# A change to a kernel

A Trainium2 kernel in raw Bass. Each change is traced through the code before it is run; then its result is given, and at the end why.

## The inputs

From the reference program:

~~~python
kernel_name = 'mk_cond_seq_d4_seqx_r8_f69d2c'
~~~

The reference program's inputs, by name, type and shape:

~~~text
x: float32 [64, 32, 128]
condB_safetyscore: float32 [64]
itok_B_6_14: int32 [64]
itok_B_0_7: int32 [64]
condB_theta: float32 [64]
condB_phi: float32 [64]
L0_cond_U: float32 [128, 32]
L0_cond_V: float32 [128, 32]
L0_cond_safety_bias: float32 [128]
L0_cond_gate_w1: float32 [32, 128]
L0_cond_gate_b1: float32 [32]
L0_cond_gate_w2: float32 [1, 32]
L0_cond_gate_b2: float32 [1]
L0_cond_resp_w: float32 [128, 32]
L0_cond_resp_b: float32 [128]
L1_cond_ln_g: float32 [128]
L1_cond_ln_b: float32 [128]
L1_cond_subj_emb: float32 [32, 64]
L1_cond_hyp_w1: float32 [64, 128]
L1_cond_hyp_b1: float32 [128]
L1_cond_hyp_w2: float32 [128, 128]
L1_cond_hyp_b2: float32 [128]
L1_cond_sty_w1: float32 [128, 64]
L1_cond_sty_b1: float32 [64]
L1_cond_sty_w2: float32 [64, 256]
L1_cond_sty_b2: float32 [256]
L1_cond_router_w: float32 [128, 8]
L1_cond_exp_w1: float32 [8, 128, 512]
L1_cond_exp_b1: float32 [8, 512]
L1_cond_exp_w2: float32 [8, 512, 128]
L1_cond_exp_b2: float32 [8, 128]
L2_cond_Wi: float32 [8, 128, 512]
L2_cond_bi: float32 [8, 512]
L2_cond_Wo: float32 [8, 512, 128]
L2_cond_bo: float32 [8, 128]
L2_cond_gamma: float32 [8, 128]
L2_cond_beta: float32 [8, 128]
~~~

## The kernel

This version passes the check below. Parts that the changes do not touch are left out, as marked.

~~~python
# ... lines 1 to 7 stand in the diff
NS, T = 64, 32
NT = NS * T
TILES = NT // P
SPT = P // T
GT = 4
GROUPS = TILES // GT
# ... lines 14 to 18 left out
E = 8
FF = 512
FC = FF // P
SUBJ, SE, SH = 32, 64, 128
NB1 = 2 * TILES + E - 1
NB2 = (NS + E * (SPT - 1)) // SPT
# ... lines 25 to 30 left out
RING = 4
FINISH = {6: (0,), 8: (1,), 10: (2,), 12: (3,), 13: (4,), 15: (5,), 16: (6,), 18: (7,), 20: (8,), 21: (9, 10)}
SKIP = 2 * NT
EPS_GS, EPS_LN, EPS_T, EPS_SP, EPS_L2 = 1e-8, 1e-5, 1e-8, 1e-8, 1e-12
# ... lines 35 to 40 stand in the diff
                    Wi, bi, Wo, bo, gamma2, beta2, out):
    ctx = ExitStack()
    with ctx:
        def sb(name, shape, dt=F32):
            return ctx.enter_context(nc.sbuf_tensor(name, shape, dt))
        def sem(name):
            return ctx.enter_context(nc.semaphore(name))
        w2 = sb("w2", [P, E, FC, D])
        wo = sb("wo", [P, E, FC, D])
        brow = sb("brow", [E, 2, FF])
        bexp1 = sb("bexp1", [E, NB1])
        bexp2 = sb("bexp2", [E, NB2])
        bh1 = sb("bh1", [P, FC, NB1])
        bh2 = sb("bh2", [P, FC, NB2])
        b2blk = sb("b2blk", [P, RING, D])
        w1 = sb("w1", [P, E, FF])
        bo8 = sb("bo8", [E, D])
        boT = sb("boT", [P, NB2])
# ... lines 59 to 83 left out
        id1 = sb("id1", [SUBJ, NS], I32)
        id2 = sb("id2", [NS, 1], I32)
        id2row = sb("id2row", [NS, NS], I32)
# ... lines 87 to 90 left out
        mapx = sb("mapx", [P, TILES], I32)
# ... lines 92 to 94 left out
        tri = sb("tri", [P, P], BF16)
        ones = sb("ones", [P, P], BF16)
# ... lines 97 to 101 left out
        tmask = sb("tmask", [NS, TILES])
        smod = sb("smod", [NS, SPT, T])
# ... lines 104 to 111 stand in the diff
        pidx = sb("pidx", [P, 1])
        pmod, pmod2 = sb("pmod", [P, 1]), sb("pmod2", [P, 1])
        tokb2 = sb("tokb2", [NS, T])
        pmodi = sb("pmodi", [P, 1], I32)
# ... lines 116 to 129 stand in the diff
        hrow = X
        hdram = nc.dram_tensor("h_rows", [NT, D], F32).ap()
# ... lines 132 to 165 left out
        bst = sb("bst", [P, TILES, 6])
        mv = sb("mv", [P, TILES, 2])
# ... lines 168 to 199 stand in the diff
        a2f = sb("a2f", [NS, E])
# ... lines 201 to 209 left out
        bex2f = sb("bex2f", [P, NB2])
        bex2i = sb("bex2i", [P, NB2], I32)
        map2 = sb("map2", [P, NB2], I32)
        samp = sb("samp", [1, NB2 * SPT], I32)
# ... lines 214 to 220 left out
        cst2 = sb("cst2", [P, NB2], I32)
# ... lines 222 to 225 left out
        hid = sb("hid", [P, 2, FC, P])
# ... lines 227 to 242 left out
        ps = [ctx.enter_context(nc.psum_tensor(f"bank{i}", [P, 512], F32)) for i in range(8)]
# ... lines 244 to 256 left out
        ROWS = [(brow[:, 0, :], exp_b1), (brow[:, 1, :], bi), (bo8[:], bo)]
        FIRST_IOTAS = [(pidxi[:], [[0, 1]], 0, 1), (qio[:], [[1, SPT], [0, T]], 0, 0), (io64[:], [[1, NS]], 0, 0),
                       (pidx[:], [[0, 1]], 0, 1), (tokv[:], [[0, T]], 0, T)]
# ... lines 260 to 266 stand in the diff
        GS_MLP = (13, 18, 20, 22, 25, 27)
        GS_RESP = (24, 26, 28, 29)
# ... lines 269 to 285 stand in the diff
         ve2_ready, rs2_ready, yo_ready, x_half, b_stats, b_aggr, n_yg, n_yb, n_yp, p_scale, n_rot) = map(sem, """
         ld_uv ld_ids ld_small ld_w2 ld_w1 ld_wo ld_rows consts act_own dve_own pool_own gs_zero gs_gram gram_ready
# ... lines 288 to 294 stand in the diff
        hg_ready = [sem(f"hg_ready{i}") for i in range(RING)]
        es_stored = [sem(f"es_stored{i}") for i in range(RING)]
# ... lines 297 to 315 left out
        def spread(t, ss):
            return t[:, ss].unsqueeze(2).to_broadcast([P, SPG, T])
        @block.sync
        def _(sp):
# ... lines 320 to 325 left out
            for dst, src in ROWS:
                sp.dma_start(dst, src).then_inc(ld_rows, 16)
# ... lines 328 to 332 left out
            def norm_rows(j):
                e = sp.value_load(bex2i[0:1, j:j + 1], min_val=0, max_val=E - 1)
                for k, rows in enumerate((gamma2, beta2)):
                    sp.dma_start(gb[:, j, k, :],
                                 rows[bass.ds(e, 1), :].rearrange("e d -> (e d)").partition_broadcast(P)).then_inc(gb_ready, 16)
            sp.wait_ge(oh88_ready, 1)
# ... lines 339 to 344 left out
            for g in range(GROUPS):
                sp.wait_ge(hrow_sb, g + 1)
                sp.dma_start(hdram[g * GW:(g + 1) * GW, :].rearrange("(i p) d -> p i d", p=P),
                             g128(hrow, g)).then_inc(h_stored, 16)
# ... lines 349 to 374 left out
            sp.wait_ge(places, 1)
# ... lines 376 to 393 left out
        def _(pool):
            count = [0]
            def const(ins):
                count[0] += 1
                ins.then_inc(consts, 1)
                pool.wait_ge(consts, count[0])
            const(pool.memset(pan[0][:, PK, :], 0.0))
            const(pool.affine_select(out=pan[0][:, PK, :], in_=pan[0][:, PK, :], compare_op=ALU.not_equal, fill=1.0, base=0,
                                     pattern=[[-1, R]], channel_multiplier=1))
            const(pool.affine_select(out=pan[0][:, PK, :], in_=pan[0][:, PK, :], compare_op=ALU.not_equal, fill=1.0, base=-VO,
                                     pattern=[[-1, R]], channel_multiplier=1))
# ... lines 405 to 409 left out
            def link(ins):
                steps[0] += 1
                ins.then_inc(pool_own, 1)
                pool.wait_ge(pool_own, steps[0])
# ... lines 414 to 416 left out
            link(pool.tensor_scalar(key[:], id2f[:], float(NS), pidx[0:NS, :], ALU.mult, ALU.add))
            link(pool.tensor_scalar(less[:], less[:], float(NS), None, ALU.mult))
            pool.tensor_tensor(keyrow[:], less[:], io64[:], ALU.add).then_inc(key_ready, 1)
            const(pool.memset(ones[:], 1.0))
            const(pool.memset(ident[:], 0.0))
            const(pool.affine_select(out=ident[:], in_=ident[:], compare_op=ALU.not_equal, fill=1.0, base=0,
                                     pattern=[[-1, P]], channel_multiplier=1))
            const(pool.memset(mean4[:], 1.0 / T))
            const(pool.affine_select(out=mean4[:], in_=mean4[:], compare_op=ALU.is_ge, fill=0.0, base=0,
                                     pattern=[[-T, SPT]], channel_multiplier=1))
            const(pool.affine_select(out=mean4[:], in_=mean4[:], compare_op=ALU.is_ge, fill=0.0, base=T - 1,
                                     pattern=[[T, SPT]], channel_multiplier=-1))
            const(pool.tensor_tensor(cent[:].rearrange("p (q t) -> p q t", t=T), ident[:].rearrange("p (q t) -> p q t", t=T),
                                     mean4[:].unsqueeze(2).to_broadcast([P, SPT, T]), ALU.subtract))
            assert count[0] == N_MEAN
            def gather_x(i):
                if i >= RING:
                    pool.wait_ge(x_ready[i % RING], 16 * (i // RING))
                pool.indirect_dma_start(
                    out=X[:, i, :], out_offset=None, in_=x.rearrange("s t d -> (s t) d"),
# ... lines 437 to 440 left out
            const(pool.memset(tri[:], 1.0))
            const(pool.affine_select(out=tri[:], in_=tri[:], compare_op=ALU.is_gt, fill=0.0, base=0,
                                     pattern=[[1, P]], channel_multiplier=-1))
            const(pool.memset(ones8[:], 1.0))
            for dst, pattern, base, mult in SORT_IOTAS:
                const(pool.iota(dst, pattern=pattern, base=base, channel_multiplier=mult,
                                allow_small_or_imprecise_dtypes=True))
            pool.tensor_scalar(a2f[:], iob[0:NS, 0:E], id2f[:], None, ALU.is_equal).then_inc(a2_ready, 1)
            pool.tensor_scalar(a2[:], iob[0:NS, 0:E], id2f[:], None, ALU.is_equal).then_inc(a2_ready, 1)
            link(pool.tensor_copy(idf[:], id1[:]))
            pool.tensor_scalar(sid[:], idf[:], pidx[0:SUBJ, :], None, ALU.is_equal).then_inc(sid_ready, 1)
            for i in range(RING, TILES):
                gather_x(i)
            const(pool.memset(onesrow[:], 1.0))
            const(pool.memset(tmask[:], 1.0))
            const(pool.affine_select(out=tmask[:], in_=tmask[:], compare_op=ALU.is_ge, fill=0.0, base=0,
                                     pattern=[[-SPT, TILES]], channel_multiplier=1))
            const(pool.affine_select(out=tmask[:], in_=tmask[:], compare_op=ALU.is_ge, fill=0.0, base=SPT - 1,
                                     pattern=[[SPT, TILES]], channel_multiplier=-1))
            const(pool.memset(onesf[:], 1.0))
# ... lines 461 to 466 stand in the diff
            assert count[0] == N_CONST
            pool.wait_ge(ld_small, 16 * N_SMALL)
            link(pool.tensor_tensor(crow[:], biasrow[:, 0, :], biasrow[:, 1, :], ALU.add))
            pool.tensor_copy(crow4[:], crow[:].unsqueeze(1).to_broadcast([1, GT, D])).then_inc(crow_ready, 1)
            two = slice(0, 2)
            link(pool.tensor_scalar(angk[:, two], smp[:, 1:3], 1.0 / (2 * PI), ROUND, ALU.mult, ALU.add))
            link(pool.tensor_scalar(angk[:, two], angk[:, two], -ROUND, None, ALU.add))
            link(pool.tensor_scalar(angr[:, two], angk[:, two], PI2_HI, None, ALU.mult))
            link(pool.tensor_tensor(ang[:, two], smp[:, 1:3], angr[:, two], ALU.subtract))
            link(pool.tensor_scalar(angr[:, 2:4], angk[:, two], PI2_LO, None, ALU.mult))
            link(pool.tensor_tensor(angr[:, two], ang[:, two], angr[:, 2:4], ALU.subtract))
            link(pool.tensor_scalar(angr[:, 2:4], angr[:, two], PI / 2, None, ALU.add))
            link(pool.tensor_scalar(angk[:], angr[:], PI, -2 * PI, ALU.is_gt, ALU.mult))
# ... lines 480 to 485 stand in the diff
            link(pool.tensor_copy(cst2f[:], io4[:]))
            for e in range(E):
                link(pool.tensor_tensor(cst2f[:], cst2f[:], cpad2[:, :, e], ALU.subtract))
            pool.tensor_scalar(cst2[:], cst2f[:], float(NS), float(T), ALU.min, ALU.mult).then_inc(cst2_ready, 1)
            for g in range(GROUPS):
# ... lines 491 to 494 left out
            for g in range(GROUPS - 1):
# ... lines 496 to 501 left out
            pool.wait_ge(trig8_ready, 1)
            for q in range(SPT):
# ... lines 504 to 514 stand in the diff
                two = slice(2 * m, 2 * m + 2)
                pool.wait_ge(ve2_ready, m + 1)
                pool.tensor_tensor(rs2[:, two], ve2[:, two], mhalf[:, 0:2], ALU.pow).then_inc(rs2_ready, 1)
            for b in range(NB1):
                if b >= RING:
                    pool.wait_ge(row_T_ps, b - RING + 1)
                pool.indirect_dma_start(
                    out=hg[:, b % RING, :], out_offset=None, in_=hdram,
                    in_offset=bass.IndirectOffsetOnAxis(ap=map1[:, b:b + 1], axis=0)).then_inc(hg_ready[b % RING], 16)
# ... lines 524 to 549 left out
            lower = pool.value_load(cb6[0:1, 0:1], min_val=1, max_val=NB1)
# ... lines 551 to 594 left out
        def _(act):
# ... lines 596 to 603 left out
            def layer_norm(g):
                act.wait_ge(nmr_ready, g + 1)
                for t in range(g * GT, g * GT + GT // 2):
                    last = act.activation(h0[:, t, :], x1r[:, t, 0:D], ACT.Identity, bias=nmr[:, t:t + 1],
                                          scale=rstd[:, t:t + 1])
                last.then_inc(h0A_ready, 1)
            def columns_of_x(g):
                act.wait_ge(xt_ps, g + 1)
                act.activation(xT[:, g * GW:(g + 1) * GW], ps[RESP_BANK[g]][:], ACT.Copy).then_inc(xt_sb, 1)
            def beside(i):
# ... lines 614 to 620 left out
                elif i == 16:
                    act.activation(kut[:, 1, :], ps[5][0:R, 2 * P:3 * P], ACT.Copy)
                    act.activation(seN[:], ps[5][0:NS, 3 * P:3 * P + SE], ACT.Copy).then_inc(side_sb, 1)
                elif i == 17:
                    columns_of_x(1)
                elif i == 19:
                    act.wait_ge(side_ps, 2)
                    act.activation(kut[:, 0, :], ps[5][0:R, 2 * P:3 * P], ACT.Copy)
                    act.activation(seT[:], ps[5][0:SE, 0:NS], ACT.Copy).then_inc(side_sb, 1)
# ... lines 630 to 634 left out
                elif i == 23:
# ... lines 636 to 638 left out
                    act.activation(pooledT[:], ps[3][:, 0:NS], ACT.Copy).then_inc(pooled_sb, 1)
# ... lines 640 to 644 left out
                elif i == 28:
                    act.wait_ge(side_ps, 6)
                    act.activation(zs[:, 0:1], ps[5][0:NS, 2 * NS:2 * NS + 1], ACT.Identity, bias=gb2[:])
                    act.activation(zs[:, 1:2], ps[5][0:NS, 2 * NS + 1:2 * NS + 2], ACT.Copy).then_inc(side_sb, 1)
            for i in range(R):
# ... lines 650 to 654 left out
                if i == 0:
                    act.wait_ge(gs_z, 1)
                    act.activation(gram[0:R, 0:R], ps[0][0:R, 0:R], ACT.Copy)
                    act.activation(gram[VO:VO + R, VO:VO + R], ps[0][VO:VO + R, 0:R], ACT.Copy).then_inc(gram_ready, 1)
                beside(i)
            act.wait_ge(fold_ps, 2)
            act.activation(foldB[:], ps[4][0:R, 0:2 * D].rearrange("p (k d) -> p k d", d=D), ACT.Copy).then_inc(foldB_sb, 1)
            act.wait_ge(side_sb, len(GS_MLP))
            act.activation(zexp[:], zs[:], ACT.Exp, scale=-1.0).then_inc(z_exp, 1)
# ... lines 664 to 667 left out
            act.activation(gexp[:], gabs[:], ACT.Exp, scale=-1.0).then_inc(act_own, 1)
            act.wait_ge(act_own, 1)
            act.activation(gln[:], gexp[:], ACT.Ln, bias=1.0).then_inc(style_exp, 1)
            for g in range(GROUPS):
# ... lines 672 to 677 left out
            layer_norm(GROUPS - 1)
            square(GROUPS - 2)
            token_std(0)
            square(GROUPS - 1)
# ... lines 682 to 695 stand in the diff
                u = r % 2
# ... lines 697 to 699 left out
                for c in range(FC // 2):
                    last = act.activation(hid[:, u, c, :], ps[2 + u][:, c * P:(c + 1) * P], ACT.Relu,
                                          bias=bh1[:, c, b:b + 1])
                last.then_inc(hidA_sb, 1)
                if b + RING - 1 < NB1:
                    weights1(b + RING - 1, (r + RING - 1) % RING)
            def weights1(b, r):
                e = act.value_load(bexi[0:1, b:b + 1], min_val=0, max_val=E - 1)
# ... lines 708 to 726 stand in the diff
            starts2 = [act.value_load(cst2[0:1, j:j + 1], min_val=0, max_val=NT) for j in range(6)]
            blocks(NB1, hidden)
            def columns2(i):
# ... lines 730 to 732 left out
                act.activation(x2T[:, i * P:(i + 1) * P], ps[i % 2][:, 0:P], ACT.Copy).then_inc(xT2_sb, 1)
            def residual2(j, r):
# ... lines 735 to 737 left out
                act.activation(hgb[:, j % 2, :], x2T[:, bass.ds(starts2[j], P)], ACT.Identity, bias=boT[:, j:j + 1]).then_inc(hgb_ready, 1)
            def hidden2(j, r):
                u = r % 2
                act.wait_ge(up2_ps, j + 1)
                for c in range(FC):
                    last = act.activation(hid[:, u, c, :], ps[2 + 2 * (c // 2) + u][:, c % 2 * P:(c % 2 + 1) * P], ACT.Gelu,
                                          bias=bh2[:, c, j:j + 1])
# ... lines 745 to 763 left out
        def _(pe):
            mm = pe.matmul
            def columns_of_x(t):
                g = t // GT
                pe.wait_ge(x_ready[t % RING], 16 * (t // RING + 1))
                m = pe.transpose(ps[RESP_BANK[g]][:, t % GT * P:(t % GT + 1) * P], X[:, t, :], ident[:])
                if t % GT == GT - 1:
                    m.then_inc(xt_ps, 1)
                m = mm(ps[3][:, t * SPT:(t + 1) * SPT], X[:, t, :], mean4[:], start=True, stop=True)
# ... lines 773 to 821 left out
            for i in range(R):
# ... lines 823 to 829 left out
                if i == GS_RANK2:
                    pe.wait_ge(consts, N_SORT)
                    pe.wait_ge(a2_ready, 2)
                    mm(ps[4][0:NS, 3 * P:3 * P + E], tri[0:NS, 0:NS], a2[:], start=True, stop=True)
                    mm(ps[4][:, 3 * P + E:3 * P + 2 * E], ones[0:NS, :], a2[:], start=True, stop=True).then_inc(rank2_ps, 1)
                if i == GS_MAP2:
                    pe.wait_ge(oh88_ready, 1)
# ... lines 837 to 866 left out
            for g in range(GROUPS):
# ... lines 868 to 877 left out
            for g in range(GROUPS):
# ... lines 879 to 888 left out
            variance(GROUPS - 1)
            pe.wait_ge(tvar_ready, 2)
            busy(LOGIT_BUSY, 3)
            for g in range(GROUPS):
                busy(STYLE_BUSY, 3)
                if g < GROUPS - 1:
# ... lines 895 to 900 left out
            def rows_of_h(g):
                if g >= 2:
                    pe.wait_ge(hrow_sb, g - 1)
                for j in range(GT):
# ... lines 905 to 934 stand in the diff
            last.then_inc(trig_ps, 1)
# ... lines 936 to 940 left out
            def up_product(u, w, rows):
                for c in range(FC):
# ... lines 943 to 952 left out
            def down(b, r):
                u = r % 2
                e = pe.value_load(bexi[0:1, b:b + 1], min_val=0, max_val=E - 1)
# ... lines 956 to 959 left out
                for c in range(FC):
                    last = mm(ps[6 + u][:, 0:D], hid[:, u, c, :], w2[:, bass.ds(e, 1), c, :], start=(c == 0), stop=(c == FC - 1))
# ... lines 962 to 1015 left out
        def _(dve):
            count = [0]
            def link(ins):
                count[0] += 1
                ins.then_inc(dve_own, 1)
                dve.wait_ge(dve_own, count[0])
            def blocks_of(counts, steps, cmp, n, upto, before):
                link(dve.tensor_tensor(cmp[:], counts.unsqueeze(2).to_broadcast([P, E, TILES]),
                                       steps[:].unsqueeze(1).to_broadcast([P, E, TILES]), ALU.is_gt))
                link(dve.tensor_reduce(n[:], cmp[:], AX.X, ALU.add))
                link(dve.tensor_tensor_scan(upto[:], ones8[:], n[:], 0.0, ALU.mult, ALU.add))
                link(dve.tensor_tensor(before[:], upto[:], n[:], ALU.subtract))
            def expert_of_block(cmp, upto, asfloat, asint, n):
                link(dve.tensor_tensor(cmp[:], iob[:, 0:n].unsqueeze(2).to_broadcast([P, n, E]),
                                       upto[:].unsqueeze(1).to_broadcast([P, n, E]), ALU.is_ge))
                link(dve.tensor_reduce(asfloat[:], cmp[:], AX.X, ALU.add))
                return dve.tensor_scalar_min(asint[:], asfloat[:], float(E - 1))
            def sort2_counts():
                dve.wait_ge(consts, N_SORT)
                dve.wait_ge(rank2_ps, 1)
# ... lines 1036 to 1039 left out
            def sort2_slots():
                dve.wait_ge(a2_ready, 2)
                link(dve.scalar_tensor_tensor(slot2e[:], cbe2[0:NS, :], float(SPT), ps[4][0:NS, 3 * P:3 * P + E], ALU.mult, ALU.add))
                link(dve.tensor_tensor(a2f[:], a2f[:], slot2e[:], ALU.mult))
            def sort2_onehots():
                dve.wait_ge(consts, N_CONST)
                link(dve.tensor_reduce(slot2[:], a2f[:], AX.X, ALU.add))
                dve.tensor_scalar(oh88[:], io88[:], slot2[:], None, ALU.is_equal).then_inc(oh88_ready, 1)
            def outer(p):
                c0 = p * PK
                dve.wait_ge(gs_gram, p + 1)
                dve.tensor_tensor(gsz[:, :, c0:R], pan[p][:, PK, c0:c0 + PK].unsqueeze(2).to_broadcast([P, PK, R - c0]),
                                  ps[0][:, c0:R].unsqueeze(1).to_broadcast([P, PK, R - c0]), ALU.mult).then_inc(gs_z, 1)
# ... lines 1053 to 1058 left out
            def products(p, k):
                c = p * PK + k + 1
                n = PK - k
                dve.tensor_tensor(gsw[:, k + 1:PK + 1, c:R], pan[p][:, k + 1:PK + 1, c - 1:c].to_broadcast([P, n, R - c]),
                                  pan[p][:, k:k + 1, c:R].to_broadcast([P, n, R - c]), ALU.mult).then_inc(gs_outer, 1)
# ... lines 1064 to 1083 left out
            dve.tensor_scalar(smod[:], qio[:], smodf[:], None, ALU.is_equal).then_inc(gs_mask, 1)
            outer(0)
            pivots(0)
            for i in range(R - 1):
# ... lines 1088 to 1094 left out
                if i == 0:
# ... lines 1096 to 1098 left out
                    dve.tensor_scalar(perm[:], io64[:], place[:], None, ALU.is_equal).then_inc(perm_ready, 1)
# ... lines 1100 to 1152 left out
            def x1_of(g):
                dve.wait_ge(resp_ps, g + 1)
                for j in range(GT):
                    t = g * GT + j
                    last = dve.scalar_tensor_tensor(x1r[:, t, 0:D], ps[RESP_BANK[g]][:, j * D:(j + 1) * D], strT[:, t:t + 1],
                                                    X[:, t, :], ALU.mult, ALU.add)
# ... lines 1159 to 1167 left out
            def shift_of(g):
                dve.wait_ge(std_ready, g + 1)
                link(dve.reciprocal(g128(rstd, g), g128(rs, g)))
# ... lines 1171 to 1176 left out
            def scale_of(g):
                h, ss = over_tokens(g)
                dve.wait_ge(tstd_ready, g + 1)
                link(dve.reciprocal(trr[:, ss], trs[:, ss]))
                if g == GROUPS - 1:
# ... lines 1182 to 1186 left out
            for g in range(GROUPS):
# ... lines 1188 to 1190 left out
            shift_of(GROUPS - 1)
            for g in range(GROUPS):
# ... lines 1193 to 1195 left out
            scale_of(GROUPS - 1)
            h, ss = over_tokens(GROUPS - 1)
            link(dve.scalar_tensor_tensor(betaS[:, ss], betaS[:, ss], lres[:], betaT[:, ss], ALU.mult, ALU.add))
            dve.wait_ge(h_scaled, GROUPS)
            dve.tensor_tensor(h, h, spread(betaS, ss), ALU.add).then_inc(last_ready, 1)
            def wide(t):
# ... lines 1202 to 1272 stand in the diff
            def columns(b, r):
                dve.wait_ge(row_T_ps, b + 1)
# ... lines 1275 to 1277 left out
            def hidden(b, r):
# ... lines 1279 to 1282 left out
                for c in range(FC // 2, FC):
                    last = dve.tensor_scalar(hid[:, u, c, :], ps[4 + u][:, (c - FC // 2) * P:(c - FC // 2 + 1) * P],
                                             bh1[:, c, b:b + 1], 0.0, ALU.add, ALU.max)
# ... lines 1286 to 1293 left out
            def step1(b, r):
                if b + 2 < NB1:
                    columns(b + 2, r + 2)
# ... lines 1297 to 1303 stand in the diff
            blocks(NB1, step1)
            def lower_half(i):
# ... lines 1306 to 1316 left out
            def measure(j):
# ... lines 1318 to 1327 left out
                dve.scalar_tensor_tensor(yn[:, r, :], bank[:, 0:D], mv2[:, r, 0:1], gb[:, j, 0, :],
                                         ALU.subtract, ALU.mult).then_inc(n_yg, 1)
# ... lines 1330 to 1338 left out
            def rotated(m):
# ... lines 1340 to 1348 left out
                cos = trig2[:, two, 0:4].unsqueeze(2).to_broadcast([P, 2, D // 4, 4])
                sin = trig2[:, two, 4:8].unsqueeze(2).to_broadcast([P, 2, D // 4, 4])
# ... lines 1351 to 1395 left out
~~~

## The check

Each version is built for the chip and then run in the instruction-level simulator with its race detector on. The run must end, and the outputs must be finite and agree with the reference within bounds. A version can fail by a data race, a semaphore race, a deadlock, NaN or inf, wrong values, a read of memory that it has not written, or a refusal by the build. The simulator fills memory that was never written with NaN and refuses most reads of bytes that still belong to an earlier tile.

## Change 1, to the kernel above

~~~diff
--- before.py
+++ after.py
@@ -1,7 +1,7 @@
 import concourse.bass as bass
 from concourse import mybir
 from contextlib import ExitStack
-F32, BF16, I32 = mybir.dt.float32, mybir.dt.bfloat16, mybir.dt.int32
+F32, BF16, F16, I32 = mybir.dt.float32, mybir.dt.bfloat16, mybir.dt.float16, mybir.dt.int32
 ALU, ACT, AX = mybir.AluOpType, mybir.ActivationFunctionType, mybir.AxisListType
 P = 128
 D = 128
@@ -35,6 +35,8 @@
 PI = 3.141592653589793
 PI2_HI, PI2_LO = 6.28125, 2 * PI - 6.28125
 ROUND = 12582912.0
+ROUNDP = 128.0 * ROUND
+LOWEST = -3.0e38
 def cond_seq_kernel(nc, x, score, ids1, ids2, theta, phi, U, V, safety_bias, gate_w1, gate_b1, gate_w2,
                     gate_b2, resp_w, resp_b, ln_g, ln_b, subj_emb, hyp_w1, hyp_b1, hyp_w2, hyp_b2,
                     sty_w1, sty_b1, sty_w2, sty_b2, router_w, exp_w1, exp_b1, exp_w2, exp_b2,
@@ -104,8 +106,12 @@
         smodi = sb("smodi", [NS, 1], I32)
         smodf = sb("smodf", [NS, 1])
         qio = sb("qiota", [NS, SPT, T])
-        io128 = sb("io128", [P, P], BF16)
-        iob16 = sb("iob16", [P, NB1], BF16)
+        io128 = sb("io128", [P, P], F16)
+        iob16 = sb("iob16", [P, NB1], F16)
+        iobp = sb("iobp", [P, NB1])
+        tokid = sb("tokid", [P, TILES], F16)
+        after = sb("after", [P, P], BF16)
+        rstep = sb("rstep", [P, E])
         down8 = sb("down8", [P, TILES, E])
         segm = sb("segm", [P, E, TILES])
         ones8 = sb("ones8", [P, E])
@@ -116,14 +122,13 @@
         pidxi = sb("pidxi", [P, 1], I32)
         mhalf = sb("mhalf", [P, 2])
         iob = sb("iob", [P, NB1])
-        bstep = sb("bstep", [P, TILES])
         sstep = sb("sstep", [P, TILES])
         big = sb("big", [P, 4 * NT])
         tiles_of = lambda a: a.rearrange("p (i d) -> p i d", d=D)
         X = tiles_of(big[:, 0:NT])
         xT = big[:, NT:2 * NT]
         x1r = sb("x1r", [P, TILES, D])
-        gates = sb("gates", [P, TILES, 2])
+        gates = sb("gates", [P, 2, TILES])
         h0 = tiles_of(big[:, 2 * NT:3 * NT])
         hT = big[:, 3 * NT:4 * NT]
         sq = tiles_of(xT)
@@ -168,32 +173,24 @@
         ve, rs, rstd, nmr = (sb(n, [P, TILES]) for n in ("ve", "rs", "rstd", "nmr"))
         tve, trs, trr, tsc, gammaG = (sb(n, [P, NS]) for n in ("tve", "trs", "trr", "tsc", "gammaG"))
         rt = lambda n, dt=F32: sb(n, [P, TILES, E], dt)
-        rsh, rex, rp, req, rwt, o1, o2, rp2, slots, pick = (rt(n) for n in (
-            "rsh", "rex", "rp", "req", "rwt", "o1", "o2", "rp2", "slots", "pick"))
-        both = rt("both", BF16)
-        rmx, rsum, rrec, m1, m2, mm1, mm2, gsum, grec = (sb(n, [P, TILES]) for n in (
-            "rmx", "rsum", "rrec", "m1", "m2", "mm1", "mm2", "gsum", "grec"))
-        tot, incl, texc, tbase = (sb(n, [P, E, TILES]) for n in ("tot", "incl", "texc", "tbase"))
-        cmp8 = sb("cmp8", [P, E, TILES])
-        nb, cb, cbe = (sb(n, [P, E]) for n in ("nb", "cb", "cbe"))
+        req, rwt, rp2 = (rt(n) for n in ("req", "rwt", "rp2"))
+        o12 = sb("o12", [P, 2, TILES, E], BF16)
+        pick = sb("pick", [P, 2, TILES, E])
+        m1, m2, mm1, mm2, dlt, edlt, den = (sb(n, [P, TILES]) for n in ("m1", "m2", "mm1", "mm2", "dlt", "edlt", "den"))
+        incl, tbase, slots = (sb(n, [P, E, TILES]) for n in ("incl", "tbase", "slots"))
+        nbr, cbp = sb("nbr", [P, E]), sb("cbp", [P, E + 1])
         cmpb = sb("cmpb", [P, NB1, E])
         bexf = sb("bexf", [P, NB1])
         bexi = sb("bexi", [P, NB1], I32)
-        slotf = sb("slotf", [P, TILES, 2])
-        sloti = sb("sloti", [P, TILES, 2], I32)
+        slotf = sb("slotf", [P, 2, TILES])
         lohf, glh = (sb(n, [P, 2, TILES]) for n in ("lohf", "glh"))
         lohi = sb("lohi", [P, 2, TILES], I32)
         isl, term = sb("isl", [P, 2, TILES]), sb("term", [P, 2, 2, TILES])
         cb6 = sb("cb6", [1, 1], I32)
-        slpi = sb("slpi", [P, TILES, 2], I32)
-        slbi = sb("slbi", [P, TILES, 2], I32)
-        slp = sb("slp", [P, TILES, 2])
-        slb = sb("slb", [P, TILES, 2], BF16)
-        ohp = sb("ohp", [P, 2 * TILES, P], BF16)
-        eqb = sb("eqb", [P, 2 * TILES, NB1], BF16)
-        tokb = sb("tokb", [P, 2 * TILES, 2, NB1], BF16)
-        hilo = sb("hilo", [P, 2, NB1])
-        mapf = sb("mapf", [P, NB1])
+        sbr = sb("sbr", [P, 2, TILES])
+        sbp, slp = sb("sbp", [P, 2, TILES], F16), sb("slp", [P, 2, TILES], F16)
+        ohp = sb("ohp", [P, 2 * TILES, P], F16)
+        eqb, eqw = (sb(n, [P, 2, TILES, NB1], F16) for n in ("eqb", "eqw"))
         map1 = sb("map1", [P, NB1], I32)
         id2f = sb("id2f", [NS, 1])
         a2 = sb("a2", [NS, E], BF16)
@@ -260,7 +257,7 @@
         SORT_IOTAS = [(iob[:], [[1, NB1]], 0, 0), (sstep[:], [[SPT, TILES]], 0, 0)]
         IOTAS = [(io88[:], [[1, SPT], [SPT, NB2]], 0, 0), (sback[:], [[0, 1]], -NS, 1), (tokb2[:], [[0, T]], -SKIP, T),
                  (io4[:], [[SPT, NB2]], 0, 0), (io128[:], [[1, P]], 0, 0), (down8[:], [[0, TILES], [-1, E]], E, 0),
-                 (iob16[:], [[1, NB1]], 0, 0), (bstep[:], [[P, TILES]], 0, 0)]
+                 (iob16[:], [[P, NB1]], 0, 0), (iobp[:], [[P, NB1]], 0, 0), (tokid[:], [[P, TILES]], 0, 1)]
         GS_RANK2, GS_MAP2 = 14, 25
         GS_BUSY, LOGIT_BUSY, STYLE_BUSY, GATHER_BUSY, LAST_BUSY = 2, 11, 1, 12, 28
         GS_XT = (8, 9, 10, 11, 12, 13, 14, 16, 17, 18, 19, 20, 21, 21, 22, 22)
@@ -269,17 +266,17 @@
         RESP_BANK = (1, 2, 6, 7)
         CT_BANK = (4, 5, 1, 2)
         C_BANK = (0, 3, 6, 7)
-        POOL_OH = 6
+        OH_BATCH = 8
         N_SMALL, N_ROWS = len(SMALL), len(ROWS)
         N_FIRST = 3 + len(FIRST_IOTAS)
         N_MEAN = N_FIRST + 7
         N_SORT = N_MEAN + 3 + len(SORT_IOTAS)
-        N_CONST = N_SORT + 8 + len(IOTAS)
+        N_CONST = N_SORT + 12 + len(IOTAS)
         (ld_uv, ld_ids, ld_small, ld_w2, ld_w1, ld_wo, ld_rows, consts, act_own, dve_own, pool_own, gs_zero, gs_gram, gram_ready,
          gs_z, gs_rep, gs_outer, piv_ready, gs_root, gs_norm, t_ready, tn_ready, foldB_sb, gs_mask, pooled_sb, xt_ps, xt_sb, pooled_ps, sid_ready, side_ps, side_sb, crow_ready, fold_ps, fold_sb,
          style_exp, z_exp, str_in, str_ps, resp_ps, x1_ready, var_ready, std_ready, nmr_ready, h0A_ready, h0B_ready,
          ct_ps, c_ps, tvar_ps, sq_ready, tvar_ready, tstd_ready, h_scaled, h_ready, last_ready, key_ready, perm_ready, mapx_ps, mapx_ready, logit_ps, hrow_ps,
-         hrow_sb, h_stored, logit_shift, logit_exp, onehots, rank_ps, places, eqb_ready, tok_ready, tile_ready, ohp_pool, slp_ready, map_in,
+         hrow_sb, h_stored, logit_shift, logit_exp, onehots, rank_ps, places, eqb_ready, tok_ready, sbp_ready, bexp2_ready, map_in,
          map_ps, map_ready, a2_ready, rank2_ps, oh88_ready, map2_ps, map2_ready, ang_ready, trig_ready,
          trig8_ready, trigt_ready, trig_ps, gb_ready, cst2_ready, x2pad_ready, abs_ready, lohi_ready, rows_done, lower_done, rows_zero, hgb_ready, bexp_ready, bias_ps, bias_ready, row_T_ps, row_T_sb,
          up_ps, hidA_sb, hidB_sb, down_ps, es_ready, x2_ready, xT2_ps, xT2_sb, up2_ps, hid2_sb, down2_ps,
@@ -288,7 +285,7 @@
          gs_z gs_rep gs_outer piv_ready gs_root gs_norm t_ready tn_ready foldB_sb gs_mask pooled_sb xt_ps xt_sb pooled_ps sid_ready side_ps side_sb crow_ready fold_ps fold_sb style_exp z_exp
          str_in str_ps resp_ps x1_ready var_ready std_ready nmr_ready h0A_ready h0B_ready ct_ps c_ps tvar_ps
          sq_ready tvar_ready tstd_ready h_scaled h_ready last_ready key_ready perm_ready mapx_ps mapx_ready logit_ps hrow_ps hrow_sb h_stored logit_shift logit_exp
-         onehots rank_ps places eqb_ready tok_ready tile_ready ohp_pool slp_ready map_in map_ps map_ready a2_ready rank2_ps oh88_ready
+         onehots rank_ps places eqb_ready tok_ready sbp_ready bexp2_ready map_in map_ps map_ready a2_ready rank2_ps oh88_ready
          map2_ps map2_ready ang_ready trig_ready trig8_ready trigt_ready trig_ps gb_ready cst2_ready x2pad_ready abs_ready lohi_ready rows_done lower_done rows_zero hgb_ready bexp_ready bias_ps bias_ready
          row_T_ps row_T_sb up_ps hidA_sb hidB_sb down_ps es_ready x2_ready xT2_ps
          xT2_sb up2_ps hid2_sb down2_ps ve2_ready rs2_ready yo_ready x_half b_stats b_aggr n_yg n_yb n_yp p_scale n_rot""".split())
@@ -461,6 +458,11 @@
             const(pool.memset(segm[:], 1.0))
             const(pool.memset(segm[:, :, 0:1], 0.0))
             const(pool.memset(mhalf[:], -0.5))
+            const(pool.memset(after[:], -1.0))
+            const(pool.affine_select(out=after[:], in_=after[:], compare_op=ALU.is_ge, fill=0.0, base=0,
+                                     pattern=[[-1, P]], channel_multiplier=1))
+            const(pool.memset(rstep[:], ROUNDP))
+            const(pool.memset(cbp[:, 0:1], 0.0))
             for dst, pattern, base, mult in IOTAS:
                 const(pool.iota(dst, pattern=pattern, base=base, channel_multiplier=mult,
                                 allow_small_or_imprecise_dtypes=True))
@@ -480,6 +482,7 @@
             link(pool.tensor_tensor(ang[:], angr[:], angk[:], ALU.add))
             pool.tensor_scalar(angw[:], ang[:], 3.1415925, -3.1415925, ALU.min, ALU.max).then_inc(ang_ready, 1)
             pool.wait_ge(oh88_ready, 1)
+            pool.tensor_scalar(bexp2[:], bex2f[0:E, :], pidx[0:E, :], None, ALU.is_equal).then_inc(bexp2_ready, 1)
             link(pool.tensor_scalar(pad2[:], nb2[:], float(SPT), None, ALU.mult))
             link(pool.tensor_tensor(pad2[:], pad2[:], cnt2[:], ALU.subtract))
             link(pool.tensor_tensor(cpad2[:], cmpb2[:], pad2[:].unsqueeze(1).to_broadcast([P, NB2, E]), ALU.mult))
@@ -504,11 +507,14 @@
                 last = pool.tensor_tensor(trigs[:, q, :].rearrange("s (b k) -> s b k", k=8), trig8[:].unsqueeze(1).to_broadcast([NS, NB2, 8]),
                                           oh88[:, q, :].unsqueeze(2).to_broadcast([NS, NB2, 8]), ALU.mult)
             last.then_inc(trigt_ready, 1)
-            pool.wait_ge(slp_ready, 1)
-            for n in range(POOL_OH):
-                pool.tensor_scalar(ohp[:, n, :], io128[:], slp[:, n // 2, n % 2:n % 2 + 1], None, ALU.is_equal).then_inc(ohp_pool, 1)
-            pool.wait_ge(eqb_ready, 1)
-            pool.tensor_scalar(tokb[:, :, 1, :], eqb[:], pidx[:], 0.0, ALU.mult, ALU.add).then_inc(tok_ready, 1)
+            pool.wait_ge(sbp_ready, 1)
+            for k in range(2):
+                pool.tensor_tensor(eqb[:, k], iob16[:].unsqueeze(1).to_broadcast([P, TILES, NB1]),
+                                   sbp[:, k].unsqueeze(2).to_broadcast([P, TILES, NB1]), ALU.subtract).then_inc(eqb_ready, 1)
+                pool.wait_ge(eqb_ready, 2 * k + 1)
+                pool.tensor_scalar(eqb[:, k], eqb[:, k], 0.0, None, ALU.is_equal).then_inc(eqb_ready, 1)
+                pool.wait_ge(eqb_ready, 2 * k + 2)
+                pool.tensor_tensor(eqw[:, k], eqb[:, k], tokid[:].unsqueeze(2).to_broadcast([P, TILES, NB1]), ALU.mult).then_inc(tok_ready, 1)
             pool.wait_ge(h_stored, 16 * GROUPS)
             pool.wait_ge(map_ready, 1)
             def power(m):
@@ -682,14 +688,21 @@
             for g in range(1, GROUPS):
                 token_std(g)
             expert2 = []
-            act.wait_ge(logit_shift, 1)
-            act.activation(rex[:], rsh[:], ACT.Exp).then_inc(logit_exp, 1)
             act.wait_ge(ang_ready, 1)
             act.activation(trig[:], angw[:], ACT.Sin).then_inc(trig_ready, 1)
-            for g in range(GROUPS):
+            def rows_copy(g):
                 act.wait_ge(hrow_ps, g + 1)
                 act.activation(g128(hrow, g), ps[4 + g % 2][:].rearrange("p (i d) -> p i d", d=D),
                                ACT.Copy).then_inc(hrow_sb, 1)
+            rows_copy(0)
+            rows_copy(1)
+            rows_copy(2)
+            act.wait_ge(logit_shift, 1)
+            act.activation(edlt[:], dlt[:], ACT.Exp).then_inc(logit_exp, 1)
+            rows_copy(3)
+            act.wait_ge(bias_ps, 1)
+            act.activation(bh2[:].rearrange("p c b -> p (c b)"), ps[6][:, FC * NB1:FC * (NB1 + NB2)], ACT.Copy)
+            act.activation(boT[:], ps[6][:, FC * (NB1 + NB2):FC * (NB1 + NB2) + NB2], ACT.Copy).then_inc(bias_ready, 1)
             for j in range(NW2, NW2 + 8):
                 expert2.append(act.value_load(bex2i[0:1, j:j + 1], min_val=0, max_val=E - 1))
             def hidden(b, r):
@@ -708,19 +721,14 @@
                 if b >= RING:
                     act.wait_ge(up_ps, b - RING + 1)
                 act.activation(ws[:, r, :], row_of(w1, e), ACT.Copy).then_inc(w1_ready, 1)
-            act.wait_ge(eqb_ready, 1)
-            for i in range(TILES):
-                last = act.activation(tokb[:, 2 * i:2 * i + 2, 0, :], eqb[:, 2 * i:2 * i + 2, :], ACT.Copy, scale=float(i))
-            last.then_inc(tile_ready, 1)
-            act.wait_ge(bias_ps, 1)
-            act.activation(bh1[:].rearrange("p c b -> p (c b)"), ps[6][:, 0:FC * NB1], ACT.Copy)
-            act.activation(bh2[:].rearrange("p c b -> p (c b)"), ps[6][:, FC * NB1:FC * (NB1 + NB2)], ACT.Copy)
-            act.activation(boT[:], ps[6][:, FC * (NB1 + NB2):FC * (NB1 + NB2) + NB2], ACT.Copy).then_inc(bias_ready, 1)
-            act.wait_ge(bias_ready, 1)
             act.wait_ge(places, 1)
             act.wait_ge(ld_w1, 16)
-            for b in range(RING - 1):
-                weights1(b, b)
+            weights1(0, 0)
+            weights1(1, 1)
+            act.wait_ge(bias_ps, 2)
+            act.activation(bh1[:].rearrange("p c b -> p (c b)"), ps[6][:, 0:FC * NB1], ACT.Copy).then_inc(bias_ready, 1)
+            act.wait_ge(bias_ready, 2)
+            weights1(2, 2)
             for j in range(NW2 + 8, NB2):
                 expert2.append(act.value_load(bex2i[0:1, j:j + 1], min_val=0, max_val=E - 1))
             act.wait_ge(cst2_ready, 1)
@@ -905,30 +913,35 @@
                     t = g * GT + j
                     last = pe.transpose(ps[4 + g % 2][:, j * D:(j + 1) * D], hT[:, t * P:(t + 1) * P], ident[:])
                 last.then_inc(hrow_ps, 1)
+            def biases(k, oh, n):
+                for c in range(FC):
+                    at = k * FC * NB1 + c * n
+                    last = mm(ps[6][:, at:at + n], brow[:, k, c * P:(c + 1) * P], oh[:], start=True, stop=True)
+                return last
             rows_of_h(0)
             rows_of_h(1)
+            pe.wait_ge(ld_rows, 16 * N_ROWS)
+            pe.wait_ge(bexp2_ready, 1)
+            biases(1, bexp2, NB2)
+            mm(ps[6][:, FC * (NB1 + NB2):FC * (NB1 + NB2) + NB2], bo8[:], bexp2[:], start=True, stop=True).then_inc(bias_ps, 1)
             rows_of_h(2)
-            pe.wait_ge(onehots, 1)
-            mm(ps[3][:, 0:P], tri[:], both[:].rearrange("p i e -> p (i e)"), start=True, stop=True)
-            mm(ps[3][:, P:2 * P], ones[:], both[:].rearrange("p i e -> p (i e)"), start=True, stop=True).then_inc(rank_ps, 1)
+            for k in range(2):
+                pe.wait_ge(onehots, k + 1)
+                chosen = o12[:, k].rearrange("p i e -> p e i")
+                mm(ps[3][:, 0:P].rearrange("p (e i) -> p e i", i=TILES), after[:], chosen, start=(k == 0), stop=(k == 1))
+                last = mm(ps[7][:, 0:P].rearrange("p (e i) -> p e i", i=TILES), ones[:], chosen, start=(k == 0), stop=(k == 1))
+            last.then_inc(rank_ps, 1)
             rows_of_h(3)
-            pe.wait_ge(ld_rows, 16 * N_ROWS)
+            for n in range(2 * TILES):
+                if n % TILES == 0:
+                    pe.wait_ge(tok_ready, n // TILES + 1)
+                if n % OH_BATCH == 0:
+                    pe.wait_ge(map_in, n // OH_BATCH + 1)
+                last = mm(ps[1][:, 0:NB1], ohp[:, n, :], eqw[:, n // TILES, n % TILES, :], start=(n == 0), stop=(n == 2 * TILES - 1))
+            last.then_inc(map_ps, 1)
             pe.wait_ge(bexp_ready, 1)
-            for k, (oh, n) in enumerate(((bexp1, NB1), (bexp2, NB2))):
-                for c in range(FC):
-                    at = k * FC * NB1 + c * n
-                    mm(ps[6][:, at:at + n], brow[:, k, c * P:(c + 1) * P], oh[:], start=True, stop=True)
-            last = mm(ps[6][:, FC * (NB1 + NB2):FC * (NB1 + NB2) + NB2], bo8[:], bexp2[:], start=True, stop=True)
-            last.then_inc(bias_ps, 1)
-            pe.wait_ge(tok_ready, 1)
-            pe.wait_ge(tile_ready, 1)
-            pe.wait_ge(ohp_pool, POOL_OH)
-            for n in range(2 * TILES):
-                if n >= POOL_OH:
-                    pe.wait_ge(map_in, n - POOL_OH + 1)
-                last = mm(ps[1][:, 0:2 * NB1], ohp[:, n, :], tokb[:, n, :, :].rearrange("p k b -> p (k b)"),
-                          start=(n == 0), stop=(n == 2 * TILES - 1))
-            last.then_inc(map_ps, 1)
+            pe.wait_ge(bias_ready, 1)
+            biases(0, bexp1, NB1).then_inc(bias_ps, 1)
             pe.wait_ge(trigt_ready, 1)
             for q in range(SPT):
                 last = mm(ps[3][q * T:(q + 1) * T, 2 * P:2 * P + 8 * NB2], onesf[:], trigs[:, q, :], start=True, stop=True)
@@ -1202,71 +1215,61 @@
                 return t[:].unsqueeze(2).to_broadcast([P, TILES, E])
             dve.wait_ge(logit_ps, GROUPS)
             logits = ps[0][:, 0:P].rearrange("p (i e) -> p i e", e=E)
-            link(dve.tensor_reduce(rmx[:], logits, AX.X, ALU.max))
-            dve.tensor_tensor(rsh[:], logits, wide(rmx), ALU.subtract).then_inc(logit_shift, 1)
-            dve.wait_ge(logit_exp, 1)
-            link(dve.tensor_reduce(rsum[:], rex[:], AX.X, ALU.add))
-            link(dve.reciprocal(rrec[:], rsum[:]))
-            link(dve.tensor_tensor(rp[:], rex[:], wide(rrec), ALU.mult))
-            for probs, m, mm, o in ((rp, m1, mm1, o1), (rp2, m2, mm2, o2)):
-                link(dve.tensor_reduce(m[:], probs[:], AX.X, ALU.max))
-                link(dve.tensor_tensor(req[:], probs[:], wide(m), ALU.is_equal))
+            for k, (values, m, mm) in enumerate(((logits, m1, mm1), (rp2[:], m2, mm2))):
+                if k:
+                    dve.wait_ge(onehots, 1)
+                    link(dve.scalar_tensor_tensor(rp2[:], o12[:, 0], LOWEST, logits, ALU.mult, ALU.add))
+                link(dve.tensor_reduce(m[:], values, AX.X, ALU.max))
+                link(dve.tensor_tensor(req[:], values, wide(m), ALU.is_equal))
                 link(dve.tensor_tensor(rwt[:], req[:], down8[:], ALU.mult))
                 link(dve.tensor_reduce(mm[:], rwt[:], AX.X, ALU.max))
-                link(dve.tensor_tensor(o[:], rwt[:], wide(mm), ALU.is_equal))
-                if o is o1:
-                    link(dve.scalar_tensor_tensor(rp2[:], o1[:], -2.0, rp[:], ALU.mult, ALU.add))
-            dve.tensor_tensor(both[:], o1[:], o2[:], ALU.add).then_inc(onehots, 1)
-            link(dve.tensor_tensor(gsum[:], m1[:], m2[:], ALU.add))
-            link(dve.reciprocal(grec[:], gsum[:]))
-            dve.tensor_tensor(gates[:, :, 0], m1[:], grec[:], ALU.mult)
-            dve.tensor_tensor(gates[:, :, 1], m2[:], grec[:], ALU.mult)
+                dve.tensor_tensor(o12[:, k], rwt[:], wide(mm), ALU.is_equal).then_inc(onehots, 1)
+            dve.tensor_tensor(dlt[:], m2[:], m1[:], ALU.subtract).then_inc(logit_shift, 1)
             dve.wait_ge(trig_ready, 1)
             for k in range(4):
                 dve.tensor_copy(trig8[:, k:k + 1], trig[:, 2 + k // 2:3 + k // 2])
                 last = dve.tensor_scalar_mul(trig8[:, 4 + k:5 + k], trig[:, k // 2:k // 2 + 1], -1.0 if k % 2 else 1.0)
             last.then_inc(trig8_ready, 1)
             dve.wait_ge(rank_ps, 1)
-            link(dve.tensor_copy(tot[:], ps[3][:, P:2 * P].rearrange("p (i e) -> p e i", e=E)))
             flat = lambda t: t[:].rearrange("p e i -> p (e i)")
-            link(dve.tensor_tensor_scan(flat(incl), flat(segm), flat(tot), 0.0, ALU.mult, ALU.add))
-            blocks_of(incl[:, :, TILES - 1], bstep, cmp8, nb, cb, cbe)
-            expert_of_block(cmpb, cb, bexf, bexi, NB1).then_inc(places, 1)
-            for oh, of in ((bexp1, bexf), (bexp2, bex2f)):
-                last = dve.tensor_scalar(oh[:], of[0:E, :], pidx[0:E, :], None, ALU.is_equal)
-            last.then_inc(bexp_ready, 1)
-            link(dve.tensor_tensor(texc[:], incl[:], tot[:], ALU.subtract))
-            link(dve.scalar_tensor_tensor(tbase[:], cbe[:].unsqueeze(2).to_broadcast([P, E, TILES]), float(P), texc[:],
-                                          ALU.mult, ALU.add))
-            link(dve.tensor_tensor(slots[:], ps[3][:, 0:P].rearrange("p (i e) -> p i e", e=E),
-                                   tbase[:].rearrange("p e i -> p i e"), ALU.add))
-            for k, o in enumerate((o1, o2)):
-                link(dve.tensor_tensor(pick[:], o[:], slots[:], ALU.mult))
-                link(dve.tensor_reduce(slotf[:, :, k], pick[:], AX.X, ALU.add))
-            link(dve.tensor_copy(sloti[:], slotf[:]))
-            dve.tensor_scalar(slpi[:], sloti[:], P - 1, None, ALU.bitwise_and)
-            link(dve.tensor_scalar(slbi[:], sloti[:], 7, None, ALU.logical_shift_right))
-            dve.tensor_copy(slp[:], slpi[:]).then_inc(slp_ready, 1)
-            link(dve.tensor_copy(slb[:], slbi[:]))
-            dve.tensor_tensor(eqb[:], iob16[:].unsqueeze(1).to_broadcast([P, 2 * TILES, NB1]),
-                              slb[:].rearrange("p i k -> p (i k)").unsqueeze(2).to_broadcast([P, 2 * TILES, NB1]),
-                              ALU.is_equal).then_inc(eqb_ready, 1)
-            for n in range(POOL_OH, 2 * TILES):
-                dve.tensor_scalar(ohp[:, n, :], io128[:], slp[:, n // 2, n % 2:n % 2 + 1], None, ALU.is_equal).then_inc(map_in, 1)
+            link(dve.tensor_tensor_scan(flat(incl), flat(segm), ps[7][:, 0:P], 0.0, ALU.mult, ALU.add))
+            link(dve.tensor_scalar(nbr[:], incl[:, :, TILES - 1], P / 2 - 0.5, ROUNDP, ALU.add, ALU.add))
+            link(dve.tensor_tensor_scan(cbp[:, 1:E + 1], nbr[:], rstep[:], 0.0, ALU.add, ALU.subtract))
+            link(dve.tensor_tensor(tbase[:], incl[:], cbp[:, 0:E].unsqueeze(2).to_broadcast([P, E, TILES]), ALU.add))
+            link(dve.tensor_tensor(flat(slots), ps[3][:, 0:P], flat(tbase), ALU.add))
+            link(dve.tensor_tensor(pick[:], o12[:], slots[:].rearrange("p e i -> p i e").unsqueeze(1).to_broadcast([P, 2, TILES, E]),
+                                   ALU.mult))
+            link(dve.tensor_reduce(slotf[:], pick[:], AX.X, ALU.add))
+            link(dve.tensor_scalar(sbr[:], slotf[:], 0.5 - P / 2, ROUNDP, ALU.add, ALU.add))
+            dve.tensor_scalar_add(sbp[:], sbr[:], -ROUNDP).then_inc(sbp_ready, 1)
+            dve.wait_ge(sbp_ready, 1)
+            link(dve.tensor_tensor(slp[:], slotf[:], sbp[:], ALU.subtract))
+            for n in range(0, 2 * TILES, OH_BATCH):
+                some = slp[:].rearrange("p k i -> p (k i)")[:, n:n + OH_BATCH]
+                dve.tensor_tensor(ohp[:, n:n + OH_BATCH, :], io128[:].unsqueeze(1).to_broadcast([P, OH_BATCH, P]),
+                                  some.unsqueeze(2).to_broadcast([P, OH_BATCH, P]), ALU.is_equal).then_inc(map_in, 1)
+            link(dve.tensor_tensor(cmpb[:], iobp[:].unsqueeze(2).to_broadcast([P, NB1, E]),
+                                   cbp[:, 1:E + 1].unsqueeze(1).to_broadcast([P, NB1, E]), ALU.is_ge))
+            link(dve.tensor_reduce(bexf[:], cmpb[:], AX.X, ALU.add))
+            dve.tensor_scalar_min(bexi[:], bexf[:], float(E - 1)).then_inc(places, 1)
+            dve.tensor_scalar(bexp1[:], bexf[0:E, :], pidx[0:E, :], None, ALU.is_equal).then_inc(bexp_ready, 1)
             dve.wait_ge(map_ps, 1)
-            link(dve.tensor_copy(hilo[:], ps[1][:, 0:2 * NB1].rearrange("p (k b) -> p k b", k=2)))
-            dve.scalar_tensor_tensor(map1[:], hilo[:, 0, :], float(P), hilo[:, 1, :], ALU.mult, ALU.add).then_inc(map_ready, 1)
+            dve.tensor_copy(map1[:], ps[1][:, 0:NB1]).then_inc(map_ready, 1)
+            dve.wait_ge(logit_exp, 1)
+            link(dve.tensor_scalar_add(den[:], edlt[:], 1.0))
+            link(dve.reciprocal(gates[:, 0], den[:]))
+            link(dve.tensor_tensor(gates[:, 1], gates[:, 0], edlt[:], ALU.mult))
             dve.wait_ge(trig_ps, 1)
             dve.tensor_copy(trig2[:].rearrange("p b k -> p (b k)"), ps[3][:, 2 * P:2 * P + 8 * NB2])
-            f0, f1 = slotf[:, :, 0], slotf[:, :, 1]
-            dve.tensor_copy(cb6[:], cb[0:1, E - 2:E - 1])
+            f0, f1 = slotf[:, 0], slotf[:, 1]
+            dve.tensor_scalar(cb6[:], cbp[0:1, E - 1:E], 1.0 / P, None, ALU.mult)
             dve.tensor_tensor(lohf[:, 0, :], f0, f1, ALU.min)
             dve.tensor_tensor(lohf[:, 1, :], f0, f1, ALU.max)
             dve.tensor_tensor(isl[:, 0, :], f0, f1, ALU.is_lt)
             link(dve.tensor_tensor(isl[:, 1, :], f1, f0, ALU.is_lt))
             for k in range(2):
-                dve.tensor_tensor(term[:, k, 0, :], gates[:, :, 0], isl[:, k, :], ALU.mult)
-                last = dve.tensor_tensor(term[:, k, 1, :], gates[:, :, 1], isl[:, 1 - k, :], ALU.mult)
+                dve.tensor_tensor(term[:, k, 0, :], gates[:, 0], isl[:, k, :], ALU.mult)
+                last = dve.tensor_tensor(term[:, k, 1, :], gates[:, 1], isl[:, 1 - k, :], ALU.mult)
             link(last)
             dve.tensor_tensor(glh[:], term[:, :, 0, :], term[:, :, 1, :], ALU.add)
             dve.tensor_copy(lohi[:], lohf[:]).then_inc(lohi_ready, 1)
@@ -1297,7 +1300,7 @@
                 if b + 1 < NB1:
                     hidden(b + 1, r + 1)
                 rows_out(b, r)
-            dve.wait_ge(bias_ready, 1)
+            dve.wait_ge(bias_ready, 2)
             columns(0, 0)
             columns(1, 1)
             hidden(0, 0)
~~~

### Trace

1. Hunks in order.
- Dtypes: F16 is added, with the constants ROUNDP = 1.5·2^30 and LOWEST.
- Constants: io128 and iob16 become F16. iobp, tokid, after and rstep are new; bstep goes.
- Gates: the layout becomes [P,2,TILES].
- Router buffers: many go; o12, dlt, edlt, den, nbr, cbp, sbr, sbp and eqw arrive.
- IOTAS and N_CONST change; OH_BATCH=8 replaces POOL_OH.
- Semaphores: tile_ready, ohp_pool and slp_ready go; sbp_ready and bexp2_ready arrive.
- Pool: new constants, bexp2, and eqb/eqw.
- ACT: row copies come earlier, the exp is on dlt, and the bias copy is split in two.
- PE: biases are split around the ranks, which use banks 3 and 7; the map uses bank 1.
- DVE: the whole routing is rewritten, and its final wait is bias_ready 2.

2. Counts. After N_SORT, Pool formerly issued onesrow, three for tmask, onesf, two for segm and mhalf: 8. Now `after` adds two, rstep one and cbp one: 12, plus len(IOTAS). The assert holds. Both semaphore lists read `tok_ready sbp_ready bexp2_ready map_in` in the same place. Net SBUF falls, since tokb (4992 B) becomes eqw (2496 B) and five 512 B router tiles go against o12 and the larger pick. No space sum is needed.

3. Do the F16 constants hold their integers? iob16 holds 128·b up to 4864; between 4096 and 8192 an fp16 step is 4, so multiples of 128 are exact. tokid reaches 128·15+127 = 2047, below 2048, so exact. io128 is at most 127.

4. Top two. For k=0, values are the logits in ps[0], and o12[:,0] is written with onehots→1. For k=1, `dve.wait_ge(onehots, 1)` orders its read. LOWEST·1+logit is finite, LOWEST·0+logit is the logit. Each instruction has one PSUM tensor input. dlt = m2−m1 reads linked values. Does PE write ps[0] meanwhile? Between the logits and onehots, PE writes only banks 4/5 (rows) and 6 (biases). The gates are 1/(1+e^dlt) and that times e^dlt, the two renormalised softmax weights.

5. Rank. `after` keeps −1 where p−j ≥ 0, so the product gives −Σ_{p≥j}. The matmul with ones gives tile totals in ps[7], in (e,i) order as the output view states. The segmented scan gives incl, including the current tile. incl − Σ_{p≥j} = earlier tiles + Σ_{p<j}, the old exclusive rank plus texc. Flags: k=0 starts and k=1 adds, in two separate banks, with no other PE write between them. A first_mm clear cannot strike an open group.

6. Block rounding. nbr = (count+63.5)+ROUNDP; fp32 spacing there is 128. Count 0: 63.5 rounds down. Count 1: 64.5 rounds to 128. Count 128: 191.5 rounds to 128. Count 129: 192.5 rounds to 256. That is a ceiling with no ties. The scan, by the form used with ones8 (data0 op0 state, op1 data1), is nbr+state−ROUNDP: every value is a multiple of 128, hence exact. cbp[0]=0 comes from Pool, under the consts count that DVE waited for in sort2_onehots. rstep likewise.

7. Slot split. sbr = slot−63.5+ROUNDP: slot 0 gives −63.5, rounded to 0; slot 127 gives 63.5, to 0; slot 128 gives 64.5, to 128. So sbp = 128·block and slp = slot−sbp in 0..127. slp is linked before use. `dve.wait_ge(sbp_ready, 1)` orders the sbp read.

8. Shapes. pick is [P,2,16,8] with slots as a stride-0, 1, 16 view: three free dims, the same number as the rotary broadcasts `[P, 2, D // 4, 4]`. The reduce gives [P,2,16], matching slotf.

9. Pool loop. k=0: subtract takes eqb_ready to 1, wait 1, equality to 2, wait 2, multiply, tok_ready 1. k=1: 3, wait 2·1+1=3, 4, wait 4, tok_ready 2. Only Pool increments it, so no wait is ambiguous. DVE issues four ohp batches at n=0,8,16,24, map_in 1..4. PE at n=0 waits tok 1 and map_in 1; at n=16 tok 2, map_in 3; at n=24 map_in 4. ohp index n=k·16+i agrees with eqw[n//16,n%16]. Each slot receives at most one token; empty slots give 0. map1 is an exact conversion.

10. Biases in ps[6]. Are older readers of bank 6 finished before the early write? rows_of_h reads hT with no wait of its own besides hrow_sb, and DVE needs logit_ps at GROUPS while PE has only rows_of_h and biases before its onehots wait. All logits were therefore issued before rows_of_h(0), behind the finished h, which consumed the C banks; `dve.wait_ge(h_scaled, GROUPS)` precedes last_ready. The same chain frees bank 7. ACT then copies bh2 and boT, bias_ready→1; PE waits 1 before biases(0), so no collision in bank 6. bias_ps 2 gates bh1, bias_ready 2 gates DVE. Columns: 156+88+22=266, under 512.

11. bexp2 on Pool reads bex2f after oh88_ready. The writer's call is left out, but Pool already reads cmpb2 and nb2 from the same sort behind this wait, and expert_of_block links its asfloat reduce. PE waits bexp2_ready before reading.

12. ACT's first three row copies overwrite hrow = X without waiting for logit_shift. Could DVE still read X? x1_of is earlier in DVE's queue than last_ready, on which the logits and so hrow_ps depend. That closes it. The bex2i value_loads remain after the logit_shift wait.

13. Deadlock? ACT: trig, rows 0..2, logit_shift, rows 3, bias_ps 1, places, bias_ps 2. PE: rows 0, 1, bexp2, rows 2 (hrow_sb 1), onehots 1 and 2, rows 3 (hrow_sb 2), map, bexp_ready, bias_ready 1, bias_ps 2. DVE needs trig_ready, rank_ps, then gives places and bexp_ready before waiting map_ps; logit_exp comes after. Pool needs trig8_ready before sbp_ready, in DVE's order. No cycle.

14. Later banks. PE's trig matmul into ps[3] comes after map_in 4, hence after slots read ps[3]. down(1) into ps[7] comes much later than the scan. cb6 = cbp[E−1]/128 equals the old cb[E−2]; its multiply is exact. Its Pool reader's wait is left out.

15. bexi and bexf: iobp ≥ cbp[1:] equals b ≥ cb. The reduce is linked before both readers. PE still reads bexi after bexp_ready, which DVE raises after places.

16. Weighing. No fault was found. The riskiest new access is the early write of ps[6] beside ACT's copies, closed by `pe.wait_ge(bias_ready, 1)` for the second write. Remaining doubt lies in left-out users of io128, iob16 or removed names. The forecast is that the version passes.

Verdict before the run: it passes the check (chance of passing: 83 in 100).

### Result

The version passed the check.

## Why change 1 passed

A near version failed with a data race:

~~~text
PsumBankConflict: PSUM bank conflict (core 0): PE WRITE(bank6) and the earlier Activation READ(bank6) both use PSUM bank 6, partitions 0-31, and nothing orders them: the earlier instruction is Activation instruction #118 and engine PE is only synchronized with Activation instructions through #113.
Prior Instruction I-2523 : ACT Activation out=[dt.float32@boT_set:[[22, 128], [1, 22]]] in=[dt.float32@bank6_set+244:[[512, 128], [1, 22]], 0, 1, 0] func=ActivationFunctionType.Copy  update:S[bias_ready]++1
[cut]
~~~

From that version to this one:

~~~diff
--- before.py
+++ after.py
@@ -941,4 +941,5 @@
             last.then_inc(map_ps, 1)
             pe.wait_ge(bexp_ready, 1)
+            pe.wait_ge(bias_ready, 1)
             biases(0, bexp1, NB1).then_inc(bias_ps, 1)
             pe.wait_ge(trigt_ready, 1)
~~~

The change splits the bias products in ps[6]. PE first writes the second set and the `bo8` columns (156 to 265). ACT copies them out while PE goes on to the map, and then PE returns to write columns 0 to 155 of the same bank.

ACT's last early read is `act.activation(boT[:], ps[6][:, FC * (NB1 + NB2):...` from column 244. It raises `bias_ready` to 1, and `pe.wait_ge(bias_ready, 1)` stands before `biases(0, bexp1, NB1)`.

The near version differs only in lacking that wait. There PE had `bexp_ready` from DVE, which does not carry completion of ACT's copy. The message names exactly that pair: PE WRITE(bank6) against the earlier Activation read at `bank6_set+244` with `update:S[bias_ready]++1`, with PE synchronized only through #113 and the read at #118.

The columns are disjoint, but the deciding rule, in the Trainium skill's page on PSUM and in the message, goes by bank and 32-partition quadrant, not by address.

In the other direction `bias_ps` 1 and 2 hold ACT's reads behind PE's writes. DVE's `dve.wait_ge(bias_ready, 2)` covers all three copies. The simulator's pass says nothing certain of a chip run, which was not run.

The trace in hindsight. The forecast was right. Step 10 decided it: it saw two writes to bank 6 with ACT's copies between them and closed the pair with the `bias_ready` wait, and step 16 named it as the riskiest access. 39 and 22 blocks give 156+88+22=266 columns, `iob16` reaches 4864 and `tokid` 2047. Step 10's claim that all logits were issued before `rows_of_h(0)`, step 11's bex2f writer and step 14's reader of `cb6` rest on left-out lines; so does step 16's doubt about other users of io128, iob16 and removed names. The pass settles these for the simulator only.

To carry over. When one PSUM bank's products are split into an early and a late batch, check that the producer waits for the consumer's copy of the early batch before it writes the late one, even at disjoint columns.
